# A change to a kernel

A Trainium2 kernel in raw Bass. Each change is traced through the code before it is run; then its result is given, and at the end why.

## The inputs

The reference program's inputs, by name, type and shape:

~~~text
x: float32 [128, 32, 512]
cond_512: float32 [128, 64]
L0_cond_weights: float32 [4, 32, 32, 3]
L0_cond_biases: float32 [4, 32]
L0_cond_mod_w: float32 [4, 32, 64]
L0_cond_mod_b: float32 [4, 32]
L0_attn_wq: float32 [512, 512]
L0_attn_bq: float32 [512]
L0_attn_wk: float32 [512, 512]
L0_attn_bk: float32 [512]
L0_attn_wv: float32 [512, 512]
L0_attn_bv: float32 [512]
L0_attn_wl: float32 [512, 512]
L0_attn_bl: float32 [512]
L0_cond2_weights: float32 [4, 32, 32, 3]
L0_cond2_biases: float32 [4, 32]
L0_cond2_mod_w: float32 [4, 32, 64]
L0_cond2_mod_b: float32 [4, 32]
L0_ffn_W_base: float32 [512, 512]
L0_ffn_b_base: float32 [512]
L0_ffn_W_gate: float32 [8, 512]
L0_ffn_W_thr: float32 [512]
L0_ffn_b_thr: float32 [1]
L0_ffn_A_w: float32 [8, 16, 512]
L0_ffn_B_w: float32 [8, 512, 16]
L1_cond_weights: float32 [4, 32, 32, 3]
L1_cond_biases: float32 [4, 32]
L1_cond_mod_w: float32 [4, 32, 64]
L1_cond_mod_b: float32 [4, 32]
L1_attn_Wq_a: float32 [512, 192]
L1_attn_q_a_ln_w: float32 [192]
L1_attn_Wq_b: float32 [192, 6144]
L1_attn_Wkv_a: float32 [512, 128]
L1_attn_kv_a_ln_w: float32 [64]
L1_attn_Wkv_b: float32 [64, 8192]
L1_attn_Wo: float32 [4096, 512]
L1_cond2_weights: float32 [4, 32, 32, 3]
L1_cond2_biases: float32 [4, 32]
L1_cond2_mod_w: float32 [4, 32, 64]
L1_cond2_mod_b: float32 [4, 32]
L1_ffn_k0: bool [512, 512]
L1_ffn_s0: float32 []
L1_ffn_k1: bool [512, 512]
L1_ffn_s1: float32 []
L1_ffn_k2: bool [512, 512]
L1_ffn_s2: float32 []
~~~

## The kernel

This version passes the check below. Parts that the changes do not touch are left out, as marked.

~~~python
from contextlib import ExitStack
import numpy as np
import concourse.bass as bass
from concourse import mybir
F32 = mybir.dt.float32
F32R = mybir.dt.float32r
U8 = mybir.dt.uint8
ALU = mybir.AluOpType
ACT = mybir.ActivationFunctionType
AX = mybir.AxisListType
P = 128
D = 512
S = 32
# ... lines 14 to 16 left out
LAYERS, TAPS = 4, 3
# ... lines 18 to 22 left out
SPLIT = ((0, 0), (1, 0), (0, 1))
H = 32
HD = 16
QR, CR, RO = 192, 64, 64
# ... lines 27 to 38 left out
def is_first(count):
    return isinstance(count, int) and count == 0
class Step:
    def __init__(self, t, half, par, groups, before):
        fixed = isinstance(t, int)
        self.conv_a = not fixed or t < groups
        self.conv_b = not fixed or 1 <= t <= groups
        self.blk = not fixed or 2 <= t <= groups + 1
        self.late = not fixed or 3 <= t
# ... lines 48 to 51 left out
        self.pa, self.pb, self.p, self.pl = par, 1 - par, par, 1 - par
    def part(self, late):
        if late:
            return self.late, self.gl, self.nl, self.ml, self.pl
        return self.blk, self.g, self.n, self.m, self.p
def steps(eng, groups, base, body):
    first = 2 if base else 3
    assert groups % 2 == 0 and groups // 2 > first
    for t in range(2 * first):
        body(Step(t, t // 2, t % 2, groups, base))
    with eng.Fori(first, groups // 2) as i:
        body(Step(2 * i, i, 0, groups, base))
        body(Step(2 * i + 1, i, 1, groups, base))
    for t in range(groups, groups + 3):
        body(Step(t, t // 2, t % 2, groups, base))
def conv_load(sp, k, st):
    if not is_first(st.na):
        sp.wait_ge(k.x1_low, st.na - 1)
# ... lines 70 to 76 stand in the diff
    n, coef = st.na, k.coef[:, st.pa, :]
    if slot == "C0" and st.conv_a:
        act.wait_ge(k.x_loaded[st.pa], 16 * st.ma + 16)
        act.wait_ge(k.coef_ready, n + 1)
        act.wait_ge(k.conv1_done, n)
        nc.scalar.activation(k.x1[:, 0, 1:1 + D], k.xin[:, st.pa, :], ACT.Copy,
                             scale=coef[:, 0:1]).then_inc(k.prescaled, 1)
    if slot == "C1" and st.conv_a:
        act.wait_ge(k.conv1_done, n + 1)
        act.wait_ge(k.conv2_done, 3 * n)
        for x2 in (k.x2_full[:, :], k.x2[:, 0, 1:1 + D]):
            mm = nc.scalar.activation(x2, k.pc[:, 0, :], ACT.Identity, bias=coef[:, 2:3],
                                      scale=coef[:, 1:2])
        mm.then_inc(k.x2_ready, 1)
    if slot == "C2" and st.conv_a:
        act.wait_ge(k.blur1_done, 3 * n)
        for m, (src, lo, cnt) in enumerate(((1, 1, D), (2, 2, D), (0, UP + 1, 1))):
            act.wait_ge(k.conv2_done, 3 * n + m + 1)
            nc.scalar.activation(k.y2[:, lo:lo + 2 * cnt - 1:2], k.pc[:, src, 0:cnt], ACT.Identity,
                                 bias=coef[:, 4:5], scale=coef[:, 3:4]).then_inc(k.y2_ready, 1)
    n, coef = st.nb, k.coef[:, st.pb, :]
    if slot in ("C3a", "C3b") and st.conv_b:
        m = 0 if slot == "C3a" else 1
        act.wait_ge(k.blur2_done, 3 * n)
        act.wait_ge(k.conv3_done, 2 * n + m + 1)
# ... lines 102 to 108 stand in the diff
    if slot == "C4" and st.conv_b:
        act.wait_ge(k.conv4_done, n + 1)
        if not is_first(n):
            act.wait_ge(k.y_turned, n - 1)
        nc.scalar.activation(k.y[:, st.pb, :], k.pc[:, 0, :], ACT.Identity,
                             bias=coef[:, 8:9], scale=coef[:, 7:8]).then_inc(k.y_ready, 1)
def conv_vector(dve, nc, k, slot, st):
    n = st.na
    if slot == "C0" and st.conv_a:
        if not is_first(n):
# ... lines 119 to 121 left out
                                    "p a c -> p (a c)"),
                                1.0, None, ALU.mult).then_inc(k.coef_ready, 1)
        dve.wait_ge(k.coef_ready, n + 1)
        dve.wait_ge(k.prescaled, n + 1)
        nc.vector.scalar_tensor_tensor(
            out=k.x1[:, 1, 1:1 + D], in0=k.xin[:, st.pa, :], scalar=k.coef[:, st.pa, 0:1],
            in1=k.x1[:, 0, 1:1 + D].bitcast(F32), op0=ALU.mult, op1=ALU.subtract
            ).then_inc(k.x1_low, 1)
    if slot == "C1" and st.conv_a:
        dve.wait_ge(k.x2_ready, n + 1)
# ... lines 132 to 138 stand in the diff
                                ).then_inc(k.x3_low, 1)
    if slot == "C2" and st.conv_a:
        dve.wait_ge(k.y2_ready, 3 * n + 3)
        dve.wait_ge(k.x4_low, n)
        nc.vector.tensor_tensor(k.blur_a[:, 0:UP + 2], k.y2[:, 0:UP + 2], k.y2[:, 1:UP + 3],
                                ALU.add).then_inc(k.blur1_done, 1)
        dve.wait_ge(k.blur1_done, 3 * n + 1)
        nc.vector.tensor_tensor(k.blur_b[:, 0:UP + 1], k.blur_a[:, 0:UP + 1],
                                k.blur_a[:, 1:UP + 2], ALU.add).then_inc(k.blur1_done, 1)
        dve.wait_ge(k.blur1_done, 3 * n + 2)
        nc.vector.tensor_tensor(k.blur_a[:, 0:UP], k.blur_b[:, 0:UP], k.blur_b[:, 1:UP + 1],
                                ALU.add).then_inc(k.blur1_done, 1)
    n = st.nb
    if slot == "C3b" and st.conv_b:
        dve.wait_ge(k.y3_ready, 2 * n + 2)
        dve.wait_ge(k.x3_low, n + 1)
        nc.vector.tensor_tensor(k.blur_a[:, 0:UP + 3], k.y3[:, 0:UP + 3], k.y3[:, 1:UP + 4],
                                ALU.add).then_inc(k.blur2_done, 1)
        dve.wait_ge(k.blur2_done, 3 * n + 1)
        nc.vector.tensor_tensor(k.blur_b[:, 0:UP + 2], k.blur_a[:, 0:UP + 2],
                                k.blur_a[:, 1:UP + 3], ALU.add).then_inc(k.blur2_done, 1)
# ... lines 160 to 166 stand in the diff
                                ).then_inc(k.x4_low, 1)
def conv_tensor(pe, nc, k, slot, st):
    def products(out, layer, pieces, low, count):
        for m, (wpart, xpart) in enumerate(SPLIT):
            if xpart == 1:
                pe.wait_ge(low, count)
            for i, (tap, x) in enumerate(pieces):
                mm = nc.tensor.matmul(out, k.convw[:, wpart, layer * TAPS + tap, :], x(xpart),
                                      start=(m + i == 0),
                                      stop=(m == len(SPLIT) - 1 and i == len(pieces) - 1))
        return mm
    def shifted(x, at, cnt, stride=1):
        return lambda part: x[:, part, at:at + (cnt - 1) * stride + 1:stride]
    n = st.na
    if slot == "C1" and st.conv_a:
        pe.wait_ge(k.prescaled, n + 1)
        if not is_first(n):
            pe.wait_ge(k.y_ready, n - 1)
        products(k.pc[:, 0, :], 0, [(tap, shifted(k.x1, tap, D)) for tap in range(TAPS)],
# ... lines 186 to 194 stand in the diff
                 k.x2_low, n + 1).then_inc(k.conv2_done, 1)
    n = st.nb
    if slot in ("C3a", "C3b") and st.conv_b:
        m = 0 if slot == "C3a" else 1
        pe.wait_ge(k.x3_high, n + 1)
        products(k.pc[:, 1 + m, :], 2,
                 [(tap, shifted(k.x3, m * D + tap, D)) for tap in range(TAPS)],
                 k.x3_low, n + 1).then_inc(k.conv3_done, 1)
    if slot == "C4" and st.conv_b:
        if st.conv_a:
# ... lines 205 to 208 left out
def residual_load(sp, k, g, n, par):
    if not is_first(n):
        sp.wait_ge(k.out_ready, n - 1)
    sp.dma_start(k.xres[:, par, :], k.src[bass.ds(g * P, P), :]).then_inc(k.res_loaded[par], 16)
def store(sp, k, g, n, par):
    sp.wait_ge(k.out_ready, n + 1)
    sp.dma_start(k.dst[bass.ds(g * P, P), :], k.xout[:, par, :]).then_inc(k.stored[par], 16)
def loads_and_stores(sp, k, d, groups, base, late):
    next_conv_weights(sp, k, d)
    def step(st):
        if st.conv_a:
            conv_load(sp, k, st)
        if late and st.late:
            residual_load(sp, k, st.gl, st.nl, st.pl)
            store(sp, k, st.gl, st.nl, st.pl)
        if not late and st.blk:
            residual_load(sp, k, st.g, st.n, st.p)
            store(sp, k, st.g, st.n, st.p)
    steps(sp, groups, base, step)
    for par in range(2):
        sp.wait_ge(k.stored[par], 8 * (base + groups))
def turn_y(pe, nc, k, st):
    pe.wait_ge(k.y_ready, st.n + 1)
    for c in range(KC):
        mm = nc.tensor.transpose(k.pb[:, 4, c * P:(c + 1) * P], k.y[:, st.p, c * P:(c + 1) * P],
                                 k.ident[:, :])
    mm.then_inc(k.y_turned, 1)
# ... lines 236 to 239 left out
def yT_high(act, nc, k, n):
    act.wait_ge(k.y_turned, n + 1)
    nc.scalar.copy(k.yTs[:, 0, :, :].rearrange("p c t -> p (c t)"),
                   k.pb[:, 4, :]).then_inc(k.yT_top, 1)
def yT_low(dve, nc, k, n, nf):
    dve.wait_ge(k.yT_top, nf + 1)
    nc.vector.tensor_tensor(k.yTs[:, 1, :, :].rearrange("p c t -> p (c t)"), k.pb[:, 4, :],
                            k.yTs[:, 0, :, :].rearrange("p c t -> p (c t)").bitcast(F32),
                            ALU.subtract).then_inc(k.yT_ready, 1)
def dense(nc, out, xT, w, cols=D, last=True):
    for c in range(KC):
        mm = nc.tensor.matmul(out, xT[:, c, :], w[:, c, 0:cols], start=(c == 0),
                              stop=last and c == KC - 1)
    return mm
def dense_split(nc, out, xT, w, parts, low=None, start=True, last=True):
    for m, (wpart, xpart) in enumerate(parts):
        if xpart == 1 and low is not None:
            low()
        for c in range(KC):
            mm = nc.tensor.matmul(out, xT[:, xpart, c, :], w[:, wpart, c, :],
                                  start=start and m + c == 0,
                                  stop=last and m == len(parts) - 1 and c == KC - 1)
    return mm
def conv_tiles(nc, ctx, k, tag, split_yT):
# ... lines 264 to 277 left out
    if split_yT:
        k.yTs = sb("yTs", [P, 2, KC, P], F32R)
# ... lines 280 to 282 left out
    k.xout = sb("xout", [P, 2, D])
# ... lines 284 to 308 left out
def prepare(nc, k, d, groups):
    with ExitStack() as ctx:
# ... lines 311 to 323 left out
        ps = ctx.enter_context(nc.psum_tensor("ps_prep", [P, 5, 512], F32))
# ... lines 325 to 336 left out
        with nc.Block() as block:
            @block.sync
            def _(sp):
                for b in range(GB):
# ... lines 341 to 343 left out
                    sp.dma_start(bias[rows, :], d["conv_b"]).then_inc(s.dloaded, 16)
# ... lines 345 to 350 left out
            def _(pool):
# ... lines 352 to 354 left out
                nc.gpsimd.affine_select(out=k.ident[:, :], in_=k.ident[:, :],
                                        compare_op=ALU.not_equal, fill=1.0, base=0,
# ... lines 357 to 360 left out
            def _(pe):
                pe.wait_ge(s.dloaded, loads)
                for b in range(GB):
                    for l in range(NL):
                        mm = nc.tensor.matmul(ps[b * S:(b + 1) * S, 4, l * groups:(l + 1) * groups],
                                              modT[:, l, :], styT[:, b:GB * groups:GB],
                                              start=True, stop=True)
                mm.then_inc(s.sty_done, 1)
                pe.wait_ge(s.sty_ready, 2)
                pe.wait_ge(s.sq_done, 3)
                for b in range(GB):
                    rows = slice(b * S, (b + 1) * S)
                    for l in range(NL):
                        mm = nc.tensor.matmul(ps[rows, b, l * groups:(l + 1) * groups],
                                              demsq[rows, l, :], stysq[rows, l, :],
                                              start=True, stop=True)
                mm.then_inc(s.dem_done, 1)
# ... lines 378 to 388 left out
            def _(dve):
# ... lines 390 to 423 left out
                nc.vector.scalar_tensor_tensor(out=tab[3], in0=st[1], scalar=0.25, in1=st[2],
                                               op0=ALU.mult, op1=ALU.mult).then_inc(s.tab_done, 1)
                nc.vector.scalar_tensor_tensor(out=tab[4], in0=st[2], scalar=0.25, in1=bl[1],
                                               op0=ALU.mult, op1=ALU.mult).then_inc(s.tab_done, 1)
                nc.vector.scalar_tensor_tensor(out=tab[5], in0=dm[2], scalar=0.125, in1=st[3],
                                               op0=ALU.mult, op1=ALU.mult).then_inc(s.tab_done, 1)
                nc.vector.scalar_tensor_tensor(out=tab[6], in0=st[3], scalar=0.125, in1=bl[2],
                                               op0=ALU.mult, op1=ALU.mult).then_inc(s.tab_done, 1)
                nc.vector.tensor_copy(tab[7], dm[3]).then_inc(s.tab_done, 1)
# ... lines 433 to 439 stand in the diff
            return ctx.enter_context(nc.sbuf_tensor(name, shape, F32))
        conv_tiles(nc, ctx, k, "a0", False)
        w = sb("wqkv", [P, 3, KC, D])
        bqkv = sb("bqkv", [P, 3, D])
        yTv = sb("yTv", [P, KC, P])
        qz = sb("qz", [P, 2, H // 2, 2, HD])
        kd = sb("kd", [P, H, 2, HD])
        v = sb("v", [P, H, HD])
        qT = sb("qT", [P, S, H])
# ... lines 449 to 473 left out
        with nc.Block() as block:
            @block.sync
            def _(sp):
# ... lines 477 to 481 left out
                loads_and_stores(sp, k, d, groups, base, True)
            @block.gpsimd
            def _(pool):
                def step(st):
                    on, g, n, m, p = st.part(True)
                    if on:
# ... lines 488 to 490 left out
                        nc.gpsimd.tensor_tensor(
                            k.xout[:, p, :], ctxt[:, :, :, :].rearrange("p c h d -> p (c h d)"),
                            k.xres[:, p, :], ALU.add).then_inc(k.out_ready, 1)
                steps(pool, groups, base, step)
            @block.scalar
            def _(act):
                act.wait_ge(k.edges_zero, EDGES * (1 + k.cond))
                conv_weights_high(act, nc, k)
                def step(st):
                    for slot in order:
                        conv_act(act, nc, k, slot, st)
                        on, g, n, m, p = st.part(slot in late)
                        if not on:
                            continue
                        if slot == "B1":
# ... lines 506 to 512 left out
                        if slot == "B2":
# ... lines 514 to 516 left out
                steps(act, groups, base, step)
            @block.tensor
            def _(pe):
                pe.wait_ge(s.wqkv_loaded, 64)
                pe.wait_ge(k.convw_split, 2 * k.cond + 2)
                def step(st):
                    for slot in order:
                        conv_tensor(pe, nc, k, slot, st)
                        on, g, n, m, p = st.part(slot in late)
                        if not on:
                            continue
                        if slot == "B0":
                            turn_y(pe, nc, k, st)
                        if slot == "B1":
# ... lines 531 to 536 left out
                        if slot == "B2":
# ... lines 538 to 540 left out
                            for i in range(C8):
                                for q in range(GB):
                                    for c in range(GB):
                                        rows = slice(q * S, (q + 1) * S)
                                        mm = nc.tensor.matmul(
# ... lines 546 to 548 left out
                            mm.then_inc(s.scores_done, 1)
                        if slot == "B3":
# ... lines 551 to 553 left out
                            for i in range(C8):
                                for c in range(GB):
                                    for q in range(GB):
                                        rows = slice(c * S, (c + 1) * S)
                                        mm = nc.tensor.matmul(
# ... lines 559 to 562 left out
                            mm.then_inc(s.pv_done, 1)
                steps(pe, groups, base, step)
            @block.vector
            def _(dve):
# ... lines 567 to 574 left out
                def step(st):
                    for slot in order:
                        conv_vector(dve, nc, k, slot, st)
                        on, g, n, m, p = st.part(slot in late)
                        if not on:
                            continue
                        if slot == "B0":
                            copy_yT(dve, nc, k, n)
                        if slot == "B1":
# ... lines 584 to 613 left out
                        if slot == "B2":
# ... lines 615 to 625 left out
                        if slot == "B3":
# ... lines 627 to 630 left out
                            nc.vector.tensor_tensor(
                                ctxh[:, :, :].rearrange("p (b n) d -> p b n d", b=GB),
                                heads[:, :, :, 0:HD],
                                rs4.unsqueeze(3).broadcast_to([P, GB, C8, HD]),
                                ALU.mult).then_inc(s.ctx_ready, 1)
                            dve.wait_ge(s.ctx_ready, 3 * g + 2)
                            dve.wait_ge(k.out_ready, n)
                            nc.vector.transpose(
                                ctxt[:, :, :, :].rearrange("p c h d -> p d h c"),
                                ctxh[:, :, :].rearrange("p n d -> p d n")
# ... lines 641 to 648 stand in the diff
        conv_tiles(nc, ctx, k, "f0", True)
        w_full = sb("w_full", [P, KC, D + AG + 1])
        w = sb("w_parts", [P, 2, KC, D + AG + 1], F32R)
        wb_full = sb("wb_full", [EX * RK, D])
        wb = sb("wb_parts", [P, 2, D], F32R)
        bbase = sb("bbase", [P, D])
        nbthr = sb("nbthr", [P, 1])
        gates = sb("gates", [P, EX])
        wts = sb("wts", [P, EX])
        sc = sb("sc", [P, 12])
# ... lines 659 to 661 left out
        hwT = sb("hwT", [P, 2, P], F32R)
        xb = sb("xb", [P, D])
# ... lines 664 to 671 left out
        s.hw_turned = ctx.enter_context(nc.semaphore("hw_turned"))
        s.hwT_high = ctx.enter_context(nc.semaphore("hwT_high"))
        s.hwT_ready = ctx.enter_context(nc.semaphore("hwT_ready"))
        s.w_split = ctx.enter_context(nc.semaphore("w_split"))
        s.f0_done = ctx.enter_context(nc.semaphore("f0_done"))
        s.xb_ready = ctx.enter_context(nc.semaphore("xb_ready"))
        STEPS = 12
        with nc.Block() as block:
            @block.sync
            def _(sp):
                sp.dma_start(w_full[:, :, 0:D], d["w_base"].rearrange("(c p) n -> p c n", p=P)
                             ).then_inc(s.wf0_loaded, 16)
                sp.dma_start(w_full[:, :, D:D + AG], d["w_ag"].rearrange("(c p) n -> p c n", p=P)
                             ).then_inc(s.wf0_loaded, 16)
                sp.dma_start(wb_full[:, :], d["w_b"]).then_inc(s.wf0_loaded, 16)
                sp.dma_start(bbase[:, :], d["b_base"].broadcast_to([P, D])
# ... lines 688 to 699 stand in the diff
                        nc.gpsimd.tensor_tensor(xb[:, :], k.xres[:, p, :], bbase[:, :], ALU.add
                                                ).then_inc(s.xb_ready, 1)
                steps(pool, groups, base, step)
            @block.scalar
            def _(act):
                act.wait_ge(k.edges_zero, EDGES * (1 + k.cond))
                conv_weights_high(act, nc, k)
                act.wait_ge(s.f0_fixed, 2)
                nc.scalar.copy(w[:, 0, :, :], w_full[:, :, :]).then_inc(s.w_split, 1)
                nc.scalar.copy(wb[:, 0, :], wb_full[:, :]).then_inc(s.w_split, 1)
                def step(st):
                    for slot in order:
                        conv_act(act, nc, k, slot, st)
                        on, g, n, m, p = st.part(slot in late)
                        if not on:
                            continue
                        if slot == "B0":
                            yT_high(act, nc, k, n)
                        if slot == "B1":
                            act.wait_ge(s.ag_done, g + 1)
                            act.wait_ge(s.gate_steps, STEPS * g)
                            nc.scalar.copy(ag[:, :], k.pb[:, 1, 0:AG]).then_inc(s.ag_ready, 1)
                            act.wait_ge(s.ag_ready, g + 1)
# ... lines 723 to 733 stand in the diff
            def _(pe):
                pe.wait_ge(s.w_split, 4)
                pe.wait_ge(k.convw_split, 2 * k.cond + 2)
                def step(st):
                    for slot in order:
                        conv_tensor(pe, nc, k, slot, st)
                        on, g, n, m, p = st.part(slot in late)
                        if not on:
                            continue
                        if slot == "B0":
                            turn_y(pe, nc, k, st)
                        if slot == "B1":
                            pe.wait_ge(k.yT_top, g + 1)
                            pe.wait_ge(s.gate_steps, STEPS * g)
# ... lines 748 to 764 stand in the diff
                steps(pe, groups, base, step)
            @block.vector
            def _(dve):
                zero_edges(nc, k)
                nc.vector.memset(w_full[:, :, D + AG:], 0.0).then_inc(s.f0_fixed, 1)
                dve.wait_ge(s.wf0_loaded, 80)
                nc.vector.tensor_scalar(nbthr[:, :], nbthr[:, :], -1.0, None, ALU.mult
                                        ).then_inc(s.f0_fixed, 1)
                dve.wait_ge(s.w_split, 2)
                nc.vector.tensor_tensor(w[:, 1, :, :], w_full[:, :, :],
                                        w[:, 0, :, :].bitcast(F32), ALU.subtract
                                        ).then_inc(s.w_split, 1)
                nc.vector.tensor_tensor(wb[:, 1, :], wb_full[:, :], wb[:, 0, :].bitcast(F32),
                                        ALU.subtract).then_inc(s.w_split, 1)
                dve.wait_ge(k.edges_zero, EDGES * (1 + k.cond))
                conv_weights_low(dve, nc, k)
                def step(st):
                    for slot in order:
                        conv_vector(dve, nc, k, slot, st)
                        on, g, n, m, p = st.part(slot in late)
                        if not on:
# ... lines 786 to 799 stand in the diff
                            v.reciprocal(thr, thr).then_inc(s.gate_steps, 1)
                            dve.wait_ge(s.gate_steps, STEPS * g + 2)
                            v.tensor_scalar(thr, thr, MAX_THRESHOLD, None, ALU.mult
                                            ).then_inc(s.gate_steps, 1)
                            dve.wait_ge(s.gate_exp, 2 * g + 2)
                            v.reciprocal(grec, gsum).then_inc(s.gate_steps, 1)
                            dve.wait_ge(s.gate_steps, STEPS * g + 4)
                            v.tensor_scalar(wts[:, :], gates[:, :], grec, thr, ALU.mult,
                                            ALU.subtract).then_inc(s.gate_steps, 1)
                            dve.wait_ge(s.gate_steps, STEPS * g + 5)
                            v.tensor_scalar(wts[:, :], wts[:, :], 0.0, None, ALU.max
                                            ).then_inc(s.gate_steps, 1)
                            dve.wait_ge(s.gate_steps, STEPS * g + 6)
                            v.reduce_sum(wsum, wts[:, :], AX.X).then_inc(s.gate_steps, 1)
                            dve.wait_ge(s.gate_steps, STEPS * g + 7)
                            v.tensor_scalar(empty, wsum, 0.0, None, ALU.is_equal
                                            ).then_inc(s.gate_steps, 1)
                            dve.wait_ge(s.gate_steps, STEPS * g + 8)
                            v.tensor_tensor(wsum, wsum, empty, ALU.add).then_inc(s.gate_steps, 1)
                            dve.wait_ge(s.gate_steps, STEPS * g + 9)
                            v.reciprocal(wrec, wsum).then_inc(s.gate_steps, 1)
                            dve.wait_ge(s.gate_steps, STEPS * g + 10)
# ... lines 822 to 827 stand in the diff
                                            ALU.mult).then_inc(s.gate_steps, 1)
                        if slot == "B2":
                            dve.wait_ge(s.hwT_high, g + 1)
                            nc.vector.tensor_tensor(hwT[:, 1, :], k.pb[:, 2, 0:P],
                                                    hwT[:, 0, :].bitcast(F32), ALU.subtract
                                                    ).then_inc(s.hwT_ready, 1)
                        if slot == "B3":
# ... lines 835 to 841 stand in the diff
    with ExitStack() as ctx:
        def sb(name, shape):
            return ctx.enter_context(nc.sbuf_tensor(name, shape, F32))
        wqn = sb("wqn", [NOPE, H, QR])
        wk = sb("wk", [NOPE, H, CR])
        wv = sb("wv", [VD, H, CR])
        wo = sb("wo", [VD, 2, H // 4, D])
        qln = sb("qln", [P, 2])
        s = Named()
        s.wqk_loaded = ctx.enter_context(nc.semaphore("wqk_loaded"))
# ... lines 852 to 864 left out
        with nc.Block() as block:
# ... lines 866 to 883 left out
            def _(pool):
                nc.gpsimd.memset(masks[:, :], 0.0).then_inc(s.mask_done, 1)
                pool.wait_ge(s.mask_done, 1)
                for b in range(GB):
                    rows = slice(b * S, (b + 1) * S)
                    nc.gpsimd.affine_select(out=masks[rows, :], in_=masks[rows, :],
                                            compare_op=ALU.is_ge, fill=MASKED, base=0,
# ... lines 891 to 893 left out
            def _(pe):
                pe.wait_ge(s.wqk_loaded, 32)
                for m in range(H // HB * 2):
# ... lines 897 to 900 left out
                    for j in range(HB):
                        mm = nc.tensor.matmul(banks[m % 2][0:hi - lo, j * CR:(j + 1) * CR],
                                              wqn[:, hb * HB + j, lo:hi], wk[:, hb * HB + j, :],
                                              start=True, stop=True)
                    mm.then_inc(s.qk_done, 1)
                pe.wait_ge(s.wv_loaded, 16)
                for m in range(H // 2):
# ... lines 908 to 911 left out
                    for j in range(2):
                        mm = nc.tensor.matmul(vbanks[m % 2][j * CR:(j + 1) * CR, :],
                                              wv[:, 2 * m + j, :], wo[:, q % 2, (2 * m + j) % QH, :],
                                              start=True, stop=True)
                    mm.then_inc(s.vo_done, 1)
# ... lines 917 to 927 left out
                    dve.wait_ge(s.qk_done, m + 1)
                    nc.vector.tensor_scalar(
                        wq[0:rows, c, hb * HB:(hb + 1) * HB, 0:CR],
                        banks[m % 2][0:rows, :].rearrange("p (h n) -> p h n", n=CR),
                        qln[0:rows, c:c + 1], None, ALU.mult).then_inc(s.qk_ready, 1)
                    nc.vector.tensor_scalar(
                        wq[0:rows, c, hb * HB:(hb + 1) * HB, CR:],
                        wq[0:rows, c, hb * HB:(hb + 1) * HB, CR:],
                        qln[0:rows, c:c + 1], None, ALU.mult)
# ... lines 937 to 944 stand in the diff
            return outer.enter_context(nc.sbuf_tensor(name, shape, F32))
        wq = keep("wq", [P, 2, H, CR + RO])
        wvo = keep("wvo", [P, H // 2, D])
        kvln = keep("kvln", [P, CR])
        masks = keep("masks", [P, S])
        prepare_latent(nc, k, d, wq, wvo, kvln, masks)
        ctx = outer
        sb = keep
        conv_tiles(nc, ctx, k, "a1", False)
# ... lines 954 to 1006 left out
        with nc.Block() as block:
            @block.sync
            def _(sp):
# ... lines 1010 to 1013 left out
                loads_and_stores(sp, k, d, groups, base, True)
            @block.gpsimd
            def _(pool):
                def step(st):
                    g = st.g
                    on, g, n, m, p = st.part(False)
                    if on:
# ... lines 1021 to 1028 left out
                steps(pool, groups, base, step)
            @block.scalar
            def _(act):
# ... lines 1032 to 1034 left out
                def step(st):
                    for slot in order:
                        conv_act(act, nc, k, slot, st)
                        on, g, n, m, p = st.part(slot in late)
                        if not on:
                            continue
                        if slot == "B1":
# ... lines 1042 to 1050 left out
                        if slot == "B2":
# ... lines 1052 to 1072 left out
                        if slot == "B3":
# ... lines 1074 to 1076 left out
                        if slot == "B4":
# ... lines 1078 to 1082 left out
                steps(act, groups, base, step)
            @block.tensor
            def _(pe):
                pe.wait_ge(s.wa_loaded, 48)
                pe.wait_ge(k.convw_split, 2 * k.cond + 2)
                def step(st):
                    for slot in order:
                        conv_tensor(pe, nc, k, slot, st)
                        on, g, n, m, p = st.part(slot in late)
                        if not on:
                            continue
                        if slot == "B0":
                            if not is_first(n):
                                pe.wait_ge(k.out_ready, n - 1)
                            turn_y(pe, nc, k, st)
                        if slot == "B1":
# ... lines 1099 to 1102 left out
                        if slot == "B2":
# ... lines 1104 to 1110 left out
                        if slot[0] == "Q":
# ... lines 1112 to 1116 left out
                            if j < NB:
                                for c, rows in enumerate((P, QR - P)):
                                    mm = nc.tensor.matmul(
# ... lines 1120 to 1123 left out
                                mm.then_inc(s.q_done, 1)
                            if j >= LAG:
# ... lines 1126 to 1129 left out
                                for h in range(4):
                                    mm = nc.tensor.transpose(
                                        k.pb[:, 2 + i % 2, h * P:(h + 1) * P], qs[:, i % 3, h, :],
                                        k.ident[:, :])
                                mm.then_inc(s.q_turned, 1)
                        if slot == "B3":
                            pe.wait_ge(s.qT_ready, NB * g + NB)
                            for m in range(2):
                                for b in range(GB):
                                    cols = slice(b * S, (b + 1) * S)
                                    mm = nc.tensor.matmul(
# ... lines 1141 to 1143 left out
                                mm.then_inc(s.sT_done, 1)
                        if slot == "B4":
                            pe.wait_ge(s.prT_ready, g + 1)
                            for b in range(GB):
                                rows = slice(b * S, (b + 1) * S)
                                for hh in range(2):
                                    mm = nc.tensor.matmul(
                                        k.pb[hh * CR:(hh + 1) * CR, b, :], kf[rows, 0:CR],
                                        prT[rows, hh:H:2, :], start=True, stop=True)
                                mm.then_inc(s.pv2_done, 1)
                        if slot == "B5":
                            pe.wait_ge(s.oT_ready, GB * g + GB)
                            for m in range(H // 2):
                                mm = nc.tensor.matmul(
                                    k.pb[:, 4, :], oT[:, m, :, :].rearrange("p b s -> p (b s)"),
                                    wvo[:, m, :], start=(m == 0), stop=(m == H // 2 - 1))
                            mm.then_inc(s.a1_done, 1)
                steps(pe, groups, base, step)
            @block.vector
            def _(dve):
# ... lines 1164 to 1168 left out
                def step(st):
                    v = nc.vector
                    for slot in order:
                        conv_vector(dve, nc, k, slot, st)
                        on, g, n, m, p = st.part(slot in late)
                        if not on:
                            continue
                        if slot == "B0":
                            copy_yT(dve, nc, k, n)
                        if slot == "B1":
# ... lines 1179 to 1210 left out
                        if slot[0] == "Q" and int(slot[1]) < NB:
# ... lines 1212 to 1219 left out
                            for lo in (0, half):
                                part = slice(lo, lo + half)
                                other = slice(half - lo, RO - lo)
                                v.tensor_tensor(
                                    r2[:, :, part], pe_[:, :, other],
                                    sin[:, part].unsqueeze(1).broadcast_to([P, 4, half]), ALU.mult
# ... lines 1226 to 1229 left out
                        if slot == "B3":
                            for m in range(2):
                                dve.wait_ge(s.sT_done, 2 * g + m + 1)
                                mm = v.transpose(sc[:, m * H // 2:(m + 1) * H // 2, :],
                                                 k.pb[:, m, :].rearrange("p (h s) -> p h s", s=S))
                            mm.then_inc(s.s_ready, 1)
# ... lines 1236 to 1248 left out
                        if slot == "B4":
                            for b in range(1, GB, 2):
                                dve.wait_ge(s.pv2_done, GB * g + b + 1)
                                v.tensor_copy(oT[:, :, b, :],
                                              k.pb[:, b, :].rearrange("p (h s) -> p h s", s=S)
                                              ).then_inc(s.oT_ready, 1)
                        if slot == "B5":
                            dve.wait_ge(s.a1_done, g + 1)
                            dve.wait_ge(k.res_loaded[p], 16 * m + 16)
                            dve.wait_ge(k.stored[p], 16 * m)
                            v.tensor_tensor(k.xout[:, p, :], k.pb[:, 4, :], k.xres[:, p, :],
# ... lines 1260 to 1267 stand in the diff
        conv_tiles(nc, ctx, k, "f1", True)
        raw = sb("raw", [P, 3, KC, D // 4], mybir.dt.int32)
        w = sb("wsign", [P, 3, 1, KC, D], F32R)
        fac = sb("fac", [P, KC])
        two = sb("two", [P, KC])
        scales = sb("scales", [P, 3])
        hid = sb("hid", [P, D])
        hT = sb("hT", [P, 2, KC, P], F32R)
        signed = ((0, 0), (0, 1))
        s = Named()
# ... lines 1278 to 1280 left out
        s.dense_done = ctx.enter_context(nc.semaphore("dense_done"))
        s.hid_ready = ctx.enter_context(nc.semaphore("hid_ready"))
        s.hid_turned = ctx.enter_context(nc.semaphore("hid_turned"))
        s.hT_high = ctx.enter_context(nc.semaphore("hT_high"))
        s.hT_ready = ctx.enter_context(nc.semaphore("hT_ready"))
        NW = 2 + 3 * KC + 1
        with nc.Block() as block:
            @block.sync
            def _(sp):
                sp.dma_start(raw[:, :, :, :], d["k_signs"].rearrange("j (c p) n -> p j c n", p=P)
# ... lines 1291 to 1297 stand in the diff
                pool.wait_ge(s.fac_ready, 1)
                nc.gpsimd.affine_select(out=fac[:, :], in_=fac[:, :], compare_op=ALU.is_ge,
                                        fill=INH, base=EXC - 1, pattern=[[-P, KC]],
                                        channel_multiplier=-1).then_inc(s.fac_ready, 1)
            @block.scalar
            def _(act):
                act.wait_ge(k.edges_zero, EDGES * (1 + k.cond))
                conv_weights_high(act, nc, k)
                act.wait_ge(s.w_ready, NW)
                def step(st):
                    for slot in order:
                        conv_act(act, nc, k, slot, st)
                        on, g, n, m, p = st.part(slot in late)
                        if not on:
                            continue
                        if slot == "B0":
                            yT_high(act, nc, k, n)
                        if slot in ("B2", "B4"):
                            layer = 0 if slot == "B2" else 1
# ... lines 1317 to 1320 left out
                        if slot in ("B1", "B3"):
                            layer = 0 if slot == "B1" else 1
# ... lines 1323 to 1327 left out
                steps(act, groups, base, step)
            @block.tensor
            def _(pe):
                pe.wait_ge(s.w_ready, NW)
                pe.wait_ge(k.convw_split, 2 * k.cond + 2)
                def step(st):
                    for slot in order:
                        conv_tensor(pe, nc, k, slot, st)
                        on, g, n, m, p = st.part(slot in late)
                        if not on:
                            continue
                        if slot == "B0":
                            turn_y(pe, nc, k, st)
                        if slot == "B1":
                            pe.wait_ge(k.yT_top, groups + g + 1)
                            dense_split(nc, k.pb[:, 0, :], k.yTs, w[:, 0, :, :, :], signed,
                                        lambda: pe.wait_ge(k.yT_ready, n + 1)
                                        ).then_inc(s.dense_done, 1)
                        if slot in ("B2", "B4"):
                            layer = 0 if slot == "B2" else 1
                            pe.wait_ge(s.hid_ready, 2 * g + layer + 1)
                            for c in range(KC):
                                mm = nc.tensor.transpose(k.pb[:, 3, c * P:(c + 1) * P],
                                                         hid[:, c * P:(c + 1) * P], k.ident[:, :])
                            mm.then_inc(s.hid_turned, 1)
# ... lines 1353 to 1359 stand in the diff
                steps(pe, groups, base, step)
            @block.vector
            def _(dve):
                zero_edges(nc, k)
                dve.wait_ge(s.signs_loaded, 32)
                dve.wait_ge(s.fac_ready, 2)
                nc.vector.tensor_scalar(two[:, :], fac[:, :], 2.0, None, ALU.mult
                                        ).then_inc(s.w_ready, 1)
                nc.vector.tensor_scalar(scales[:, 0:2], scales[:, 0:2], 2.0, None, ALU.mult
                                        ).then_inc(s.w_ready, 1)
# ... lines 1370 to 1384 left out
                def step(st):
                    for slot in order:
                        conv_vector(dve, nc, k, slot, st)
                        on, g, n, m, p = st.part(slot in late)
                        if not on:
                            continue
                        if slot == "B0":
                            yT_low(dve, nc, k, n, groups + g)
                        if slot in ("B2", "B4"):
                            layer = 0 if slot == "B2" else 1
# ... lines 1395 to 1399 left out
                        if slot == "B5":
# ... lines 1401 to 1403 left out
                            nc.vector.scalar_tensor_tensor(
                                out=k.xout[:, p, :], in0=k.pb[:, 2, :], scalar=scales[:, 2:3],
                                in1=k.xres[:, p, :], op0=ALU.mult, op1=ALU.add
                                ).then_inc(k.out_ready, 1)
                steps(dve, groups, base, step)
PHASES = [phase_attention, phase_experts, phase_latent, phase_signs]
def program(nc, d, out, groups):
    with ExitStack() as ctx:
# ... lines 1412 to 1429 left out
        k.y3_ready = ctx.enter_context(nc.semaphore("y3_ready"))
# ... lines 1431 to 1435 left out
        k.out_ready = ctx.enter_context(nc.semaphore("out_ready"))
# ... lines 1437 to 1441 left out
        k.convw = ctx.enter_context(nc.sbuf_tensor("convw", [P, 2, LAYERS * TAPS, P], F32R))
# ... lines 1443 to 1445 left out
        k.pc = ctx.enter_context(nc.psum_tensor("pc", [P, 3, 512], F32))
        k.pb = ctx.enter_context(nc.psum_tensor("pb", [P, 5, 512], F32))
# ... lines 1448 to 1454 left out
def kernel(**inputs):
# ... lines 1456 to 1469 left out
    host = {
# ... lines 1471 to 1476 left out
        "conv_b": np.stack([a[c + "_biases"] for c in conds]).reshape(-1, S).T,
# ... lines 1478 to 1510 left out
~~~

## The check

Each version is built for the chip and then run in the instruction-level simulator with its race detector on. The run must end, and the outputs must be finite and agree with the reference within bounds. A version can fail by a data race, a semaphore race, a deadlock, NaN or inf, wrong values, a read of memory that it has not written, or a refusal by the build. The simulator fills memory that was never written with NaN and refuses most reads of bytes that still belong to an earlier tile.

## Change 1, to the kernel above

~~~diff
--- before.py
+++ after.py
@@ -70,7 +70,7 @@
     sp.dma_start(k.xin[:, st.pa, :], k.src[bass.ds(st.ga * P, P), :]
                  ).then_inc(k.x_loaded[st.pa], 16)
 def conv_act(act, nc, k, slot, st):
-    if slot == "C4" and st.conv_a:
+    if slot == "X3H" and st.conv_a:
         act.wait_ge(k.blur1_done, 3 * st.na + 3)
         act.wait_ge(k.conv3_done, 2 * st.na)
         nc.scalar.copy(k.x3[:, 0, 1:1 + UP], k.blur_a[:, 0:UP]).then_inc(k.x3_high, 1)
@@ -102,7 +102,7 @@
         nc.scalar.activation(k.y3[:, 2 + m * D:2 + (m + 1) * D], k.pc[:, 1 + m, :],
                              ACT.Identity, bias=coef[:, 6:7],
                              scale=coef[:, 5:6]).then_inc(k.y3_ready, 1)
-    if slot == "C1" and st.conv_b:
+    if slot == "X4H" and st.conv_b:
         act.wait_ge(k.blur2_done, 3 * n + 3)
         act.wait_ge(k.conv4_done, n)
         nc.scalar.copy(k.x4[:, 0, 0:UP + 1], k.blur_a[:, 0:UP + 1]).then_inc(k.x4_high, 1)
@@ -132,7 +132,7 @@
         nc.vector.tensor_tensor(k.x2[:, 1, 1:1 + D], k.x2_full[:, :],
                                 k.x2[:, 0, 1:1 + D].bitcast(F32), ALU.subtract
                                 ).then_inc(k.x2_low, 1)
-    if slot == "C4" and st.conv_a:
+    if slot == "X3L" and st.conv_a:
         dve.wait_ge(k.x3_high, n + 1)
         nc.vector.tensor_tensor(k.x3[:, 1, 1:1 + UP], k.blur_a[:, 0:UP],
                                 k.x3[:, 0, 1:1 + UP].bitcast(F32), ALU.subtract
@@ -160,7 +160,7 @@
         dve.wait_ge(k.blur2_done, 3 * n + 2)
         nc.vector.tensor_tensor(k.blur_a[:, 0:UP + 1], k.blur_b[:, 0:UP + 1],
                                 k.blur_b[:, 1:UP + 2], ALU.add).then_inc(k.blur2_done, 1)
-    if slot == "C1" and st.conv_b:
+    if slot == "X4L" and st.conv_b:
         dve.wait_ge(k.x4_high, n + 1)
         nc.vector.tensor_tensor(k.x4[:, 1, 0:UP + 1], k.blur_a[:, 0:UP + 1],
                                 k.x4[:, 0, 0:UP + 1].bitcast(F32), ALU.subtract
@@ -186,9 +186,11 @@
                  k.x1_low, n + 1).then_inc(k.conv1_done, 1)
     if slot == "C2" and st.conv_a:
         pe.wait_ge(k.x2_ready, n + 1)
-        pe.wait_ge(k.y3_ready, 2 * n)
+        if not is_first(n):
+            pe.wait_ge(k.y3_ready, 2 * n - 1)
         products(k.pc[:, 1, :], 1, [(0, shifted(k.x2, 1, D)), (2, shifted(k.x2, 0, D))],
                  k.x2_low, n + 1).then_inc(k.conv2_done, 1)
+        pe.wait_ge(k.y3_ready, 2 * n)
         products(k.pc[:, 2, :], 1, [(1, shifted(k.x2, 1, D))],
                  k.x2_low, n + 1).then_inc(k.conv2_done, 1)
         products(k.pc[:, 0, 0:2], 1, [(2, shifted(k.x2, D, 2))],
@@ -433,7 +435,8 @@
                 nc.vector.tensor_copy(tab[8], bl[3]).then_inc(s.tab_done, 1)
                 dve.wait_ge(s.tab_done, 11)
 def phase_attention(nc, k, d, groups, base):
-    order = ("C0", "C3a", "B3", "B0", "C3b", "B1", "C1", "C2", "B2", "C4")
+    order = ("C0", "B0", "C3a", "C1", "B3", "C3b", "B1", "X4L", "C2", "X4H", "C4", "B2", "X3H",
+             "X3L")
     late = ("B3",)
     with ExitStack() as ctx:
         def sb(name, shape):
@@ -641,8 +644,9 @@
                                 ).then_inc(s.ctx_ready, 1)
                 steps(dve, groups, base, step)
 def phase_experts(nc, k, d, groups, base):
-    order = ("C0", "C3a", "B0", "C3b", "B1", "C1", "C2", "B2", "C4", "B3")
-    late = ()
+    order = ("C0", "B0", "B2", "C3a", "B3", "C1", "C3b", "X4L", "C2", "B1", "X4H", "C4", "G0",
+             "X3H", "X3L", "G1")
+    late = ("B2", "B3")
     with ExitStack() as ctx:
         def sb(name, shape, dt=F32):
             return ctx.enter_context(nc.sbuf_tensor(name, shape, dt))
@@ -688,12 +692,12 @@
                              ).then_inc(s.wf0_loaded, 16)
                 sp.dma_start(nbthr[:, :], d["b_thr"].broadcast_to([P, 1])
                              ).then_inc(s.wf0_loaded, 16)
-                loads_and_stores(sp, k, d, groups, base, False)
+                loads_and_stores(sp, k, d, groups, base, True)
             @block.gpsimd
             def _(pool):
                 pool.wait_ge(s.wf0_loaded, 80)
                 def step(st):
-                    on, g, n, m, p = st.part(False)
+                    on, g, n, m, p = st.part(True)
                     if on:
                         pool.wait_ge(k.res_loaded[p], 16 * m + 16)
                         pool.wait_ge(k.out_ready, n)
@@ -723,11 +727,13 @@
                             nc.scalar.activation(ez, ag[:, AG - 1:AG], ACT.Exp,
                                                  bias=nbthr[:, :], scale=-1.0
                                                  ).then_inc(s.gate_exp, 1)
+                        if slot == "G1":
                             act.wait_ge(s.ntop_ready, 2 * g + 2)
                             nc.scalar.activation(gates[:, :], ag[:, EX * RK:AG - 1], ACT.Exp,
                                                  bias=ntop, accum_out=gsum).then_inc(s.gate_exp, 1)
                         if slot == "B2":
                             act.wait_ge(s.hw_turned, g + 1)
+                            act.wait_ge(s.f0_done, g)
                             nc.scalar.copy(hwT[:, 0, :], k.pb[:, 2, 0:P]).then_inc(s.hwT_high, 1)
                 steps(act, groups, base, step)
             @block.tensor
@@ -748,17 +754,18 @@
                             dense_split(nc, k.pb[:, 1, 0:AG + 1], k.yTs, w[:, :, :, D:], SPLIT,
                                         lambda: pe.wait_ge(k.yT_ready, n + 1)
                                         ).then_inc(s.ag_done, 1)
-                            pe.wait_ge(k.out_ready, n)
-                            dense_split(nc, k.pb[:, 0, :], k.yTs, w[:, :, :, 0:D], SPLIT, last=False)
+                            pe.wait_ge(k.out_ready, n - 1)
+                            dense_split(nc, k.pb[:, 3 * p, :], k.yTs, w[:, :, :, 0:D], SPLIT, last=False)
                         if slot == "B2":
                             pe.wait_ge(s.gate_steps, STEPS * g + STEPS)
+                            pe.wait_ge(s.hwT_ready, g)
                             nc.tensor.transpose(k.pb[:, 2, 0:P],
                                                 hw[:, :, :].rearrange("p e r -> p (e r)"),
                                                 k.ident[:, :]).then_inc(s.hw_turned, 1)
                         if slot == "B3":
                             pe.wait_ge(s.hwT_ready, g + 1)
                             for wpart, xpart in SPLIT:
-                                mm = nc.tensor.matmul(k.pb[:, 0, :], hwT[:, xpart, :],
+                                mm = nc.tensor.matmul(k.pb[:, 3 * p, :], hwT[:, xpart, :],
                                                       wb[:, wpart, :], start=False,
                                                       stop=(wpart, xpart) == SPLIT[-1])
                             mm.then_inc(s.f0_done, 1)
@@ -786,14 +793,15 @@
                             continue
                         if slot == "B0":
                             yT_low(dve, nc, k, n, g)
-                        if slot == "B1":
-                            v = nc.vector
+                        v = nc.vector
+                        if slot == "G0":
                             dve.wait_ge(s.ag_ready, g + 1)
                             v.tensor_reduce(ntop, ag[:, EX * RK:AG - 1], AX.X, ALU.max
                                             ).then_inc(s.ntop_ready, 1)
                             dve.wait_ge(s.ntop_ready, 2 * g + 1)
                             v.tensor_scalar(ntop, ntop, -1.0, None, ALU.mult
                                             ).then_inc(s.ntop_ready, 1)
+                        if slot == "G1":
                             dve.wait_ge(s.gate_exp, 2 * g + 1)
                             v.tensor_scalar(thr, ez, 1.0, None, ALU.add).then_inc(s.gate_steps, 1)
                             dve.wait_ge(s.gate_steps, STEPS * g + 1)
@@ -822,6 +830,7 @@
                             v.tensor_scalar(wts[:, :], wts[:, :], wrec, LORA_SCALE, ALU.mult,
                                             ALU.mult).then_inc(s.gate_steps, 1)
                             dve.wait_ge(s.gate_steps, STEPS * g + 11)
+                            dve.wait_ge(s.hw_turned, g)
                             v.tensor_tensor(hw[:, :, :],
                                             ag[:, 0:EX * RK].rearrange("p (e r) -> p e r", e=EX),
                                             wts[:, :].unsqueeze(2).broadcast_to([P, EX, RK]),
@@ -835,7 +844,7 @@
                             dve.wait_ge(s.f0_done, g + 1)
                             dve.wait_ge(s.xb_ready, g + 1)
                             dve.wait_ge(k.stored[p], 16 * m)
-                            nc.vector.tensor_tensor(k.xout[:, p, :], k.pb[:, 0, :], xb[:, :],
+                            nc.vector.tensor_tensor(k.xout[:, p, :], k.pb[:, 3 * p, :], xb[:, :],
                                                     ALU.add).then_inc(k.out_ready, 1)
                 steps(dve, groups, base, step)
 def prepare_latent(nc, k, d, wq, wvo, kvln, masks):
@@ -937,8 +946,8 @@
 def phase_latent(nc, k, d, groups, base):
     NB = 8
     LAG = 2
-    order = ("C0", "B0", "C3a", "B1", "C3b", "C1", "B2", "Q0", "Q1", "Q2", "C2", "Q3", "Q4", "Q5",
-             "Q6", "Q7", "Q8", "Q9", "B3", "B5", "C4", "B4")
+    order = ("C0", "B0", "C3a", "B1", "C1", "C3b", "B2", "Q0", "Q1", "C2", "X4L", "X4H", "Q2", "Q3",
+             "Q4", "X3L", "X3H", "Q5", "Q6", "Q7", "Q8", "Q9", "B3", "B5", "C4", "B4")
     late = ("B5",)
     with ExitStack() as outer:
         def keep(name, shape):
@@ -1260,8 +1269,9 @@
                                             ALU.add).then_inc(k.out_ready, 1)
                 steps(dve, groups, base, step)
 def phase_signs(nc, k, d, groups, base):
-    order = ("C0", "C3a", "B0", "C3b", "B1", "C1", "B2", "C2", "B3", "C4", "B4", "B5")
-    late = ()
+    order = ("C0", "B0", "B4", "C3a", "C1", "C3b", "B5", "B1", "X4L", "C2", "X4H", "B2", "C4", "B3",
+             "X3H", "X3L")
+    late = ("B4", "B5")
     with ExitStack() as ctx:
         def sb(name, shape, dt=F32):
             return ctx.enter_context(nc.sbuf_tensor(name, shape, dt))
@@ -1291,7 +1301,7 @@
                              ).then_inc(s.signs_loaded, 16)
                 sp.dma_start(scales[:, :], d["s_scales"].broadcast_to([P, 3])
                              ).then_inc(s.signs_loaded, 16)
-                loads_and_stores(sp, k, d, groups, base, False)
+                loads_and_stores(sp, k, d, groups, base, True)
             @block.gpsimd
             def _(pool):
                 nc.gpsimd.memset(fac[:, :], 1.0).then_inc(s.fac_ready, 1)
@@ -1353,7 +1363,8 @@
                         if slot in ("B3", "B5"):
                             layer = 1 if slot == "B3" else 2
                             pe.wait_ge(s.hT_high, 2 * g + layer)
-                            pe.wait_ge(k.out_ready, n)
+                            if slot == "B5":
+                                pe.wait_ge(k.out_ready, n)
                             dense_split(nc, k.pb[:, layer, :], hT, w[:, layer, :, :, :], signed,
                                         lambda: pe.wait_ge(s.hT_ready, 2 * g + layer)
                                         ).then_inc(s.dense_done, 1)
~~~

### Trace

1. The hunks, in order.
 - conv_act: the copy into `k.x3[:, 0]` moves from slot C4 to X3H, and the copy into `k.x4[:, 0]` from C1 to X4H (ACT; `x3_high`, `x4_high`).
 - conv_vector: the low part of x3 moves from C4 to X3L, that of x4 from C1 to X4L (DVE; `x3_low`, `x4_low`).
 - conv_tensor C2: the `y3_ready` wait is split into 2n-1 before bank pc 1 and 2n before bank pc 2.
 - phase_attention: a new order; late stays B3.
 - phase_experts: a new order, with B2 and B3 late; loads, stores and Pool use the late group; the gate splits into G0 and G1; the output alternates between banks pb 0 and 3; new waits on `f0_done`, `hwT_ready`, `hw_turned`.
 - phase_latent: a new order.
 - phase_signs: a new order, B4 and B5 late; the `out_ready` wait stays for B5 only.

2. Group numbering, since the defining lines are left out. PE at C1 waits `k.y_ready, n - 1` with n = na before it overwrites pc 0. C4 comes later in the same step, so the last C4 already run belongs to the preceding step, and its nb must be na-2. In the same step, therefore, nb = na-1. `conv_b` with `1 <= t <= groups` beside `t < groups` agrees with this.

3. The pc banks at C2. y3_ready rises by one at C3a and one at C3b. Group n-1 gives 2(n-1)+1 = 2n-1 after C3a and 2n after C3b. Bank 1 carries C3a's half (`1 + m`, m = 0) and bank 2 carries C3b's. Both increments come from ACT, which the Trainium skill calls strict FIFO. At n = 1 the waits are 1 and 2; n = 0 skips the first. Closed by `pe.wait_ge(k.y3_ready, 2 * n)` ahead of the second product.

4. X3H and X3L. X3H waits `blur1_done` 3n+3 and `conv3_done` 2n, so group n-1 is consumed before x3 is overwritten. X3L waits `x3_high` n+1. The next writer of blur_a, C3b's blur2, waits `k.x3_low, n + 1` for its nb, which is the same group. Closed by that line.

5. X4H and X4L in attention, order `"C3b", "B1", "X4L", "C2", "X4H"`. DVE stops at X4L on `x4_high`, which ACT gives after its own C2. Can ACT pass C2 while DVE is stopped? ACT's C2 needs `blur1_done` 3n, which is the previous group, and `conv2_done` from PE. PE's C2 needs `x2_ready` (ACT C1) and `x2_low` (DVE C1, earlier in the order). PE does not need X4L there. ACT then reaches X4H, whose `blur2_done` 3nb+3 came from DVE's C3b. DVE continues to X4L and then C2. No cycle here.

6. The same question in experts and signs. Experts has `"C1", "C3b", "X4L", "C2", "B1", "X4H"`; signs has `"C3b", "B5", "B1", "X4L", "C2", "X4H"`. X4L precedes C2 in both. In experts ACT also passes B1, which needs `ag_done`; PE's B1 needs yT of B0, issued earlier on ACT and DVE, and gate_steps of the earlier group. No cycle shows in the experts lines.

7. Experts banks and gate. Group g opens its accumulation in bank 3*p with last=False and B3 closes it one step later at the same parity: blk uses par at t, late uses 1-par at t+1, which is the same value. Between them B1 of g+1 would use the other bank, and in any case B3 of g precedes it. The bank's reuse by g+2 waits `out_ready, n - 1`, which means group n-2 was read out. pb 3 collides with no printed bank of experts: ag is 1, hw is 2, yT is 4.
 hw is rewritten only after `hw_turned, g`. pb 2 is rewritten only after `hwT_ready, g`. hwT high is rewritten only after `f0_done, g`. ag is rewritten after `gate_steps, STEPS * g`. ntop is rewritten in G0 after DVE's preceding G1 waited gate_exp 2g+2. Each closes on its quoted wait.
 yTs: ACT's yT_high of the next group waits `y_turned`, and PE issues that transpose after B1's matmuls; the skill states that matmuls complete in program order.

8. Latent, order `"Q0", "Q1", "C2", "X4L", "X4H", "Q2"`. Here C2 stands before X4L. Does DVE's C2 need X4L of the same step? C2 on DVE holds `dve.wait_ge(k.x4_low, n)` with n = na, and X4L raises `x4_low` for n = nb = na-1.
 Let B be the base of latent, so `x4_low` = B when it begins.
 - t = 0: na = B. The wait for B is met; conv_b is false, so no X4L runs and x4_low stays B.
 - t = 1: na = B+1 and nb = B. DVE runs C3b (blur2 of group B), reaches C2 and waits `x4_low` >= B+1. The only printed increment of x4_low is the one in conv_vector's X4L, which would raise it from B to B+1, and it sits behind this wait on the same queue.
 The wait is never met.

9. Could another engine release it? ACT may reach X4H, copy blur_a and raise `x4_high`, but that does not move `x4_low`. In the previous order C1 stood before C2, and the X4L work hung on C1, so the wait was satisfied then. Now DVE stands still; PE's conv4, ACT's C4 and the following turn_y cannot proceed either. A middle trip would repeat the same order, but t = 1 is an unrolled step and blocks first.

10. The remaining places in signs. B4 and B5 move to the next step, before B1 of the new group. PE's B3 for layer 1 writes pb 1, while `out_ready` guards layer 2's pb 2 read at B5; the reader of pb 1 is hid, in left-out lines. hid and hT are reused across late B4 and the new B1 under left-out waits. No fault is shown, and signs comes after latent in `PHASES`.

11. Attention's B0 now precedes late B3. The bank that B3's products use is in left-out lines, so nothing is concluded; pb 4 itself is read by copy_yT, and B1 follows.

12. Weighing. The latent DVE queue waits at C2, t = 1, on an increment that its own later slot X4L must give; this holds on every schedule. Nothing printed in attention or experts, which come earlier, shows a race. The forecast is a hang in the latent phase.

Verdict before the run: it deadlocks (chance of passing: 3 in 100).

### Result

The version deadlocked.

~~~text
DeadlockException: Deadlock detected!
simulate(): machine quiescent with 21 timeline(s) still parked — deadlock:
  core 0 I-6148: parked on SemWait { wait: SyncWait { sync_type: semaphore, id: 123, ant_name: Some("out_ready"), wait_mode: sem_ge_imm, wait_value: Some(65), wait_reg: None }, receive_overhead_ns: 0 }
  core 0 I-6227: parked on SemWait { wait: SyncWait { sync_type: semaphore, id: 191, ant_name: Some("s_ready"), wait_mode: sem_ge_imm, wait_value: Some(1), wait_reg: None }, receive_overhead_ns: 35 }
  core 0 I-6320: parked on SemWait { wait: SyncWait { sync_type: semaphore, id: 115, ant_name: Some("blur1_done"), wait_mode: sem_ge_imm, wait_value: Some(198), wait_reg: None }, receive_overhead_ns: 4 }
  core 0 I-7005: parked on SemWait { wait: SyncWait { sync_type: semaphore, id: 109, ant_name: Some("x4_low"), wait_mode: sem_ge_imm, wait_value: Some(65), wait_reg: None }, receive_overhead_ns: 29 }
[cut]
~~~

## Trying a fix

Step 8 found it: I-7005, at PE's C4, waits `x4_low` for 65, the same value as step 8's DVE wait, B+1 with B = 64, and I-6320's `blur1_done` 198 is X3H starved by that DVE queue. X4L must precede C2; moving it alone keeps the ACT order. The message is cut; the other printed orders are sound.

~~~diff
--- before.py
+++ after.py
@@ -947,5 +947,5 @@
     NB = 8
     LAG = 2
-    order = ("C0", "B0", "C3a", "B1", "C1", "C3b", "B2", "Q0", "Q1", "C2", "X4L", "X4H", "Q2", "Q3",
+    order = ("C0", "B0", "C3a", "B1", "C1", "C3b", "B2", "Q0", "Q1", "X4L", "C2", "X4H", "Q2", "Q3",
              "Q4", "X3L", "X3H", "Q5", "Q6", "Q7", "Q8", "Q9", "B3", "B5", "C4", "B4")
     late = ("B5",)
~~~

DVE now raises `x4_low` for nb before C2 asks for na = nb + 1. X4L itself waits on ACT's X4H, behind ACT's C2, whose products need only DVE's earlier C1 and the previous group's blur, so no new cycle closes. No count changes. The remaining risk is a fault in signs, which this deadlock hid, through the late B4 and B5 and their left-out waits; its printed waits look complete. Chance of passing: 87 in 100.

The patched version passed the check.

The run confirms that moving `"X4L"` ahead of `"C2"` cures the deadlock; signs ran through as well. It was not run on a chip. The patch makes C2 wait for nothing more, since it needed that increment anyway. `"X4L", "X4H", "C2"` would also fit the printed waits (not run). The forecast's "need only" is false: PE's C2 also waits on `x2_ready` and `y3_ready`, both raised by earlier ACT slots. The forecast that no new cycle closes rested as well on left-out lines of the latent slots B1, B2, Q0 and Q1, which stand before C2. Hunks not tested alone are not proven.

## Why change 1 failed

On one in-order queue, a wait has to stand after the increment it needs when that queue alone gives it. The rule comes from the code, together with the Trainium skill's statement that VectorE's queue is strict FIFO. Before the change the low part of x4 hung on slot C1, ahead of C2, in every phase's order. A chip would hang on the same wait (not run).

The trace in hindsight. The forecast was right, and step 8 decided it. Step 9's remark that ACT may reach X4H is borne out by ACT standing at the later X3H. Steps 10 and 11 rested partly on left-out lines, and the body of `copy_yT`, step 11's reader of pb 4, is not printed. The patched version keeps every other hunk, so the doubts left there did not fail in the simulator; that says nothing about the chip.

To carry over. When work is moved to new slots in a per-engine order, check in every phase's own order that each wait stands after the same-queue increment it needs, using the group number each slot has at the first trips.
